# A change to a kernel

A Trainium2 kernel in raw Bass. Each change is traced through the code before it is run; then its result is given, and at the end why.

## The reference

~~~python
import numpy as np
import jax
import jax.numpy as jnp
def _softmax(x, axis=-1):
    return jax.nn.softmax(x, axis=axis)
def _gelu(x):
    return jax.nn.gelu(x, approximate=True)
def _silu(x):
    return jax.nn.silu(x)
def _sigmoid(x):
    return jax.nn.sigmoid(x)
def _layernorm(x, axis=-1, eps=1e-5):
    m = jnp.mean(x, axis=axis, keepdims=True)
    v = jnp.var(x, axis=axis, keepdims=True)
    return (x - m) / jnp.sqrt(v + eps)
def _scatter_add(tgt, idx, src, axis=0):
    return tgt.at[idx].add(src)
def _segment_sum(src, seg, n):
    return jax.ops.segment_sum(src, seg, n)
kernel_name = 'mk_adj_resnorm_d1_adj_256_fcae62'
def setup_inputs(seed: int = 0):
    np.random.seed(seed)
    _w = jnp.asarray
    def _rec_inputs():
        import jax
        import jax.numpy as jnp
        _gk = jax.random.key(seed)
        x = -0.0002928 + 1 * jax.random.normal(jax.random.fold_in(_gk, 1), (8, 2048, 256), jnp.float32)
        _a = jax.random.bernoulli(jax.random.fold_in(_gk, 2), 0.015625, (8, 2048, 2048))
        _a = jnp.logical_or(_a, jnp.swapaxes(_a, -1, -2))
        _a = jnp.logical_or(_a, jnp.eye(2048, dtype=bool))
        adj = _a.astype(jnp.int32)
        return x, adj
    x, adj = _rec_inputs()
    def _L0_gnn_setup():
        import jax, jax.numpy as jnp
        import numpy as np
        ALPHA = 0.2
        NEG_INF = -9000000000000000.0
        key = jax.random.key(seed)
        k1, k2, k3, k4 = jax.random.split(key, 4)
        B, N, D = (8, 2048, 256)
        h = jax.random.normal(k1, (B, N, D), dtype=jnp.float32)
        adj = jax.random.randint(k2, (B, N, N), 0, 2, dtype=jnp.int32)
        W = jax.random.normal(k3, (D, D), dtype=jnp.float32) * (1.0 / np.sqrt(D))
        a = jax.random.normal(k4, (2 * D, 1), dtype=jnp.float32) * 0.05
        return {'h': h, 'adj': adj, 'W': W, 'a': a}
    _L0_gnn_all = _L0_gnn_setup()
    _L0_gnn_in = {k: v for k, v in _L0_gnn_all.items() if k in ('W', 'a', )}
    del _L0_gnn_all
    return {
        "x": x,
        "adj": adj,
        "L0_gnn_W": _L0_gnn_in["W"],
        "L0_gnn_a": _L0_gnn_in["a"],
    }
def reference(x, adj, L0_gnn_W, L0_gnn_a):
    import jax
    import jax.numpy as jnp
    def _L0_gnn_ref(h, adj, W, a):
        import jax, jax.numpy as jnp
        import numpy as np
        ALPHA = 0.2
        NEG_INF = -9000000000000000.0
        Wh = jnp.einsum('bnd,od->bno', h, W)
        D = Wh.shape[-1]
        a1, a2 = (a[:D, 0], a[D:, 0])
        s1 = Wh @ a1
        s2 = Wh @ a2
        e = jax.nn.leaky_relu(s1[:, :, None] + s2[:, None, :], negative_slope=ALPHA)
        e = jnp.where(adj > 0, e, NEG_INF)
        attention = jax.nn.softmax(e, axis=-1)
        h_prime = jnp.einsum('bij,bjd->bid', attention, Wh)
        return h_prime
    x = _layernorm(x + _L0_gnn_ref(x, adj, L0_gnn_W, L0_gnn_a), axis=-1)
    return x
_drawn_inputs = setup_inputs
def setup_inputs(seed=0):
    import zlib
    import numpy as np
    out = dict(_drawn_inputs(seed))
    spreads = {}
    factors = {}
    for name, (base, spread) in spreads.items():
        noise = np.random.default_rng([zlib.crc32(name.encode()), seed]).standard_normal(out[name].shape)
        drawn = base * np.exp(spread * noise) if base else spread * noise
        out[name] = jnp.asarray(drawn.astype(out[name].dtype))
    for name, factor in factors.items():
        out[name] = (out[name] * factor).astype(out[name].dtype)
    return out
~~~

## The kernel

This version passes the check below. Parts that the changes do not touch are left out, as marked.

~~~python
import math
from contextlib import ExitStack
import concourse.bass as bass
from concourse import mybir
P = 128
ALPHA = 0.2
NEG_INF = -9.0e15
LN_EPS = 1e-5
SCORE_BOUND = 6.0
VAR_MIN, VAR_MAX = 1e-3, 256.0
XW_SCALE = 64.0
WH_SCALE = XW_SCALE * XW_SCALE
D_SCALE = 16.0
LOG_D = math.log(D_SCALE / WH_SCALE)
Q_SCALE = 64.0
LOG_Q = math.log(Q_SCALE)
Q_MIN = Q_SCALE * math.exp(-(1 - ALPHA) * SCORE_BOUND)
Q_MAX = Q_SCALE * math.exp((1 - ALPHA) * SCORE_BOUND)
ROUND_DOWN = 1 - 2.0 ** -11
ALU = mybir.AluOpType
ACT = mybir.ActivationFunctionType
F32 = mybir.dt.float32
# ... lines 23 to 27 left out
AX_X = mybir.AxisListType.X
QE, CE, DE = range(3)
NX = 3
S2, S1 = range(2)
class Count:
    def __init__(self):
        self.base, self.n = 0, 0
    def round(self, base):
        self.base, self.n = base, 0
    def add(self, k=1):
        self.n += k
        return self.base + self.n
def gat_kernel(nc, x, adj, W, a, out):
    B, N, D = x.shape
    KB = D // P
    NT = N // P
    R = 4
    GR = R * P
    GN = N // GR
    TQ = 4
    QC = TQ * P
    NM = NX + D
    D1 = D - 1
    PM = NX + D1
    NG = NM + 2
    STEPS = B * NT
    GROUPS = B * GN
    XS = 3
    XT = 3
    QD = 8
# ... lines 58 to 61 left out
    s1_dram = nc.dram_tensor("s1_rows", [GROUPS, GR], F32, kind="Internal").ap()
    with ExitStack() as ctx:
        def sb(name, shape, dt=F32):
            return ctx.enter_context(nc.sbuf_tensor(name, shape, dt))
        def psum(name, shape, dt=F32):
            return ctx.enter_context(nc.psum_tensor(name, shape, dt))
        def sem(name):
            return ctx.enter_context(nc.semaphore(name))
# ... lines 70 to 79 left out
        xr = sb("xr", [P, 2, R, D])
        wt_hl = sb("wt_hl", [P, 2, KB, PM], F16)
        xT = sb("xT", [P, XT, 2, KB, P], F16)
        yb = sb("yb", [P, 2, R, D])
# ... lines 84 to 87 left out
        rd = sb("rd", [P, 2])
        sums = sb("sums", [P, 2, R])
        nmu = sb("nmu", [P, 2, R])
        ssq = sb("ssq", [P, 2, R])
        ve = sb("ve", [P, 2, R])
        rs = sb("rs", [P, 2])
        nb = sb("nb", [P, 2])
# ... lines 95 to 100 left out
        consts = sb("consts", [P, 6])
# ... lines 102 to 106 left out
        st = sb("st", [P, 6])
        mv = sb("mv", [P, 2])
# ... lines 109 to 113 left out
        acc = [psum(f"acc{i}", [P, 512]) for i in range(2)]
# ... lines 115 to 137 left out
        xT_ps = sem("xT_ps")
        xT_hi_ok = sem("xT_hi_ok")
        xT_ok = sem("xT_ok")
        wt_hi_ok = sem("wt_hi_ok")
        wt_lo_ok = sem("wt_lo_ok")
        wh_ps = sem("wh_ps")
        ext_ok = sem("ext_ok")
        dj_ok = sem("dj_ok")
        hi_ok = sem("hi_ok")
        lo_ok = sem("lo_ok")
        acc_ps = sem("acc_ps")
        words_ok = sem("words_ok")
        y_ok = sem("y_ok")
        up_ok = sem("up_ok")
        z_ok = sem("z_ok")
        last_ok = sem("last_ok")
        wp_ok = sem("wp_ok")
        mean_ok = sem("mean_ok")
        var_ok = sem("var_ok")
        last_st = sem("last_st")
        last_mv = sem("last_mv")
        sq_ok = sem("sq_ok")
        rs_ok = sem("rs_ok")
        o_ok = sem("o_ok")
        ok_all = sem("ok_all")
        ok_all_chain = sem("ok_all_chain")
        ok_ps = sem("ok_ps")
        verdict_ok = sem("verdict_ok")
        checked = sem("checked")
        g_x_in = sem("g_x_in")
        g_xT_ps = sem("g_xT_ps")
        g_xT_ok = sem("g_xT_ok")
        g_wh_ps = sem("g_wh_ps")
        g_wh_ok = sem("g_wh_ok")
        g_s2_out = sem("g_s2_out")
        g_s2_in = sem("g_s2_in")
        g_adj_in = sem("g_adj_in")
        g_xr_in = sem("g_xr_in")
        g_mask_ok = sem("g_mask_ok")
        g_e_ok = sem("g_e_ok")
        g_p_ok = sem("g_p_ok")
        g_pT_ps = sem("g_pT_ps")
        g_pT_ok = sem("g_pT_ok")
# ... lines 181 to 186 left out
        g_chain = sem("g_chain")
        dve_chain = sem("dve_chain")
        pool_chain = sem("pool_chain")
        hi_chain = sem("hi_chain")
        U0, A0 = 2, 1
        wp = yb[:, 1].rearrange("p r d -> p (r d)")[:, 0:KB * PM].rearrange("p (k o) -> p k o", k=KB)
        g_x = xg[:, 0, 0]
        g_xT = s1r[:, 0, 0:KB * P].rearrange("p (k n) -> p k n", k=KB)
# ... lines 195 to 197 left out
        g_pT = w[:, 0].rearrange("p t q -> p (t q)")[:, 0:N].rearrange("p (t q) -> p t q", t=NT)
        g_xr, g_y, g_sq, g_out = xr[:, 0, 0], yb[:, 0, 0], yb[:, 0, 1], yb[:, 1, 0]
        g_ps_t = acc + [ps_c, ps_e]
        g_s2_dram = s1_dram.rearrange("(b g) c -> b (g c)", b=B)
        word_half = words[:].bitcast(F16).rearrange("p s (k h) -> p s k h", h=2)
        w_half = w[:].bitcast(F16).rearrange("p g t (i h) -> p g t h i", h=2)
        LOW, HIGH = 0, 1
# ... lines 205 to 209 left out
        HI, LO = 0, 1
        first_bank = [ps_c, ps_e]
        block = ctx.enter_context(nc.Block())
        class At:
            def __init__(self, b, gp, gpar, c, par):
                self.b, self.gp, self.gpar, self.c, self.par = b, gp, gpar, c, par
                self.G = b * GN + gp * 2 + gpar
                self.s = self.G * 4 + c
                self.after_first = self.s > 0
                self.proj = self.G + 4 < GROUPS
                self.xpose = self.s + 17 < STEPS
                self.s1_out = self.G < GROUPS - 3
                self.split = self.G < GROUPS - 1
                self.fold = c % 2 == 1 and self.s > 1 and self.s + 5 < STEPS
                self.mask = self.s + 7 < STEPS
        def row_home(r):
            return r // R % 2, r % R, r % 2
        def x_home(X):
            if X == XS:
                return xr[:, 1], x_first, 16
            slot, turn = (X, 1) if X < XS else ((X - 1) % XS, (X - 1) // XS + 1)
            return xg[:, slot], x_in[slot], turn * 16
        def wait(eng, s, value):
            if not isinstance(value, int) or value > 0:
                eng.wait_ge(s, value)
        def run(group):
            for g in range(GROUPS):
                group(g // GN, g % GN // 2, g % 2, g // GN % 2)
        @block.sync
        def _(sp):
# ... lines 240 to 242 left out
            def known(*values):
                for value in values:
                    if not isinstance(value, int):
                        sp.compute_val(value)
            def x_rows(X):
                return xf[bass.ds(X * GR, GR), :].rearrange("(c p) d -> p c d", p=P)
            def load_quad(X, c, masks):
                src = adjf[bass.ds(X * GR, GR), c * QC:(c + 1) * QC].rearrange("(p r) j -> p r j", r=R)
                known(src.offset * 4, masks)
                wait(sp, mask_ok, masks)
                sp.dma_start(adj_q[:, c], src).then_inc(adj_in[c], 16)
            def load_x(X):
                home, signal, _ = x_home(X)
                if X > XS:
                    sp.wait_ge(xT_ps, (X - (3 if X > 6 else 4)) * 4 + 4)
                sp.dma_start(home, x_rows(X)).then_inc(signal, 16)
            def load_residual(X):
                sp.dma_start(xr[:, X % 2], x_rows(X)).then_inc(xr_in[X % 2], 16)
            for X in range(4):
                load_x(X)
# ... lines 263 to 267 left out
            def group(b, gp, gpar, par):
                G = b * GN + gp * 2 + gpar
                if G + 6 < GROUPS:
                    load_x(G + 6)
                if -1 <= G < GROUPS - 2:
                    src = s1_dram[bass.ds(G + 2, 1), :].broadcast_to([P, GR])
                    wait(sp, s1_out[gpar], 32 * b + 16 * gp + 32)
                    wait(sp, w_ok, G * 4 + 4)
                    sp.dma_start(s1r[:, gpar], src).then_inc(s1_in[gpar], 16)
                for c in range(4):
                    X, slot = (G + 2, 3) if c == 0 else (G + 3, c - 1)
                    if 1 < X < GROUPS:
                        load_quad(X, slot, G * 4 + c + 8)
                    if c == 1 and 0 <= G < GROUPS - 1:
                        wait(sp, mean_ok, G * 4)
                        if G == 0:
                            sp.wait_ge(xT_ps, NT)
# ... lines 285 to 287 left out
            def general():
                with sp.Fori(0, B) as b:
                    with sp.Fori(0, NT) as t:
                        k = b * NT + t
                        rows = xf[bass.ds(k * P, P), :]
                        known(k + 1, rows.offset * 4)
                        sp.wait_ge(g_xT_ps, k + 1)
                        sp.dma_start(g_x, rows).then_inc(g_x_in, 16)
                    row = g_s2_dram[bass.ds(b, 1), :]
                    known((b + 1) * NT + 1, row.offset * 4)
                    sp.wait_ge(g_wh_ok, (b + 1) * NT + 1)
                    with nc.allow_non_contiguous_dma("one word of a partition and tile"):
                        sp.dma_start(row.rearrange("o (t p) -> p (o t)", p=P), g_wh[:, :, NM + S2]).then_inc(g_s2_out, 16)
                    known((b + 1) * 16)
                    sp.wait_ge(g_s2_out, (b + 1) * 16)
                    sp.dma_start(g_s2, row.broadcast_to([P, N])).then_inc(g_s2_in, 16)
                    with sp.Fori(0, NT) as t:
                        k = b * NT + t
                        rows, arows, orows = xf[bass.ds(k * P, P), :], adjf[bass.ds(k * P, P), :], outf[bass.ds(k * P, P), :]
                        known(k + 1, rows.offset * 4, arows.offset * 4, orows.offset * 4)
                        sp.wait_ge(g_mask_ok, k + 1)
                        sp.dma_start(g_adj, arows).then_inc(g_adj_in, 16)
                        sp.wait_ge(g_res_ok, k + 1)
                        sp.dma_start(g_xr, rows).then_inc(g_xr_in, 16)
                        sp.wait_ge(g_y_ok, k + 1)
                        sp.dma_start(orows, g_out).then_inc(g_stored, 16)
                sp.wait_ge(g_stored, B * NT * 16 + 16)
# ... lines 315 to 318 left out
        def _(pool):
            nc.gpsimd.memset(ident[:], 0.0).then_inc(ident_zero, 1)
            pool.wait_ge(ident_zero, 1)
            nc.gpsimd.affine_select(out=ident[:], in_=ident[:], compare_op=ALU.not_equal, fill=1.0, base=0,
                                    pattern=[[-1, P]], channel_multiplier=1).then_inc(ident_ok, 1)
            pool.wait_ge(consts_ok, 14)
            K = 2
            def four_words(X):
                wait(pool, ext_ok, X * 4 + 4)
                four = qc[:, bass.ds(X * 4, 4), :]
                nc.gpsimd.tensor_tensor(word_half[:, bass.ds(X * 4, 4), :, HIGH], four,
                                        down[:], ALU.mult).then_inc(hi_chain, 1)
                wait(pool, hi_chain, X + 1)
                nc.gpsimd.tensor_tensor(word_half[:, bass.ds(X * 4, 4), :, LOW], four,
                                        word_half[:, bass.ds(X * 4, 4), :, HIGH],
                                        ALU.subtract).then_inc(words_ok, 1)
            def group(b, gp, gpar, par):
                for c in range(4):
                    at = At(b, gp, gpar, c, par)
                    if c == 2 and at.proj:
                        four_words(at.G + 4)
                    slot, row, i = row_home(at.s)
                    s = at.s
                    if c == 0:
                        wait(pool, xr_in[slot], 32 * b + 16 * gp + 16)
                        wait(pool, stored[slot], 32 * b + 16 * gp + 16)
                        nc.gpsimd.tensor_tensor(yb[:, slot, :, D1:D], xr[:, slot, :, D1:D], zeros[:], ALU.add).then_inc(last_ok, 1)
                    if s == STEPS - 1:
                        last_row(slot, row, i)
                        return
                    wait(pool, y_ok, s + 1 + U0)
                    nc.gpsimd.tensor_tensor(tot[:, i:i + 1], sums[:, slot, row:row + 1], xr[:, slot, row, D1:D],
                                            ALU.add).then_inc(pool_chain, 1)
                    wait(pool, last_ok, at.G + 1)
                    wait(pool, pool_chain, s * K + 1)
                    nc.gpsimd.tensor_tensor(nmu[:, slot, row:row + 1], tot[:, i:i + 1], consts[:, 2:3],
                                            ALU.mult).then_inc(mean_ok, 1)
                    wait(pool, sq_ok, s + 1)
                    nc.gpsimd.tensor_scalar(ve[:, slot, row:row + 1], ssq[:, slot, row:row + 1], 1.0 / D, LN_EPS,
                                            ALU.mult, ALU.add).then_inc(var_ok, 1)
                    wait(pool, o_ok, s - 1)
                    wait(pool, var_ok, s + 1)
                    nc.gpsimd.tensor_tensor(rs[:, i:i + 1], ve[:, slot, row:row + 1], consts[:, 1:2], ALU.pow).then_inc(pool_chain, 1)
                    wait(pool, mean_ok, s + 1)
                    wait(pool, pool_chain, s * K + 2)
                    nc.gpsimd.tensor_tensor(nb[:, i:i + 1], nmu[:, slot, row:row + 1], rs[:, i:i + 1],
                                            ALU.mult).then_inc(rs_ok, 1)
            def last_row(slot, row, i):
                pool.wait_ge(last_mv, 1)
                nc.gpsimd.tensor_scalar(ve[:, slot, row:row + 1], mv[:, 1:2], 1.0, LN_EPS,
                                        ALU.mult, ALU.add).then_inc(var_ok, 1)
                pool.wait_ge(o_ok, STEPS - 2)
                nc.gpsimd.tensor_scalar(nmu[:, slot, row:row + 1], mv[:, 0:1], -1.0, 0.0,
                                        ALU.mult, ALU.add).then_inc(mean_ok, 1)
                pool.wait_ge(var_ok, STEPS)
                nc.gpsimd.tensor_tensor(rs[:, i:i + 1], ve[:, slot, row:row + 1], consts[:, 1:2], ALU.pow).then_inc(pool_chain, 1)
                pool.wait_ge(mean_ok, STEPS)
                pool.wait_ge(pool_chain, (STEPS - 1) * K + 1)
                nc.gpsimd.tensor_tensor(nb[:, i:i + 1], nmu[:, slot, row:row + 1], rs[:, i:i + 1],
                                        ALU.mult).then_inc(rs_ok, 1)
            for X in range(GN):
                four_words(X)
            run(group)
        @block.tensor
        def _(pe):
            pe.wait_ge(ident_ok, 1)
            pe.wait_ge(w_in, 32)
            for kb in range(KB):
                for ob in range(KB):
                    mm = pe.transpose(acc[0][:, kb * D + ob * P:kb * D + (ob + 1) * P],
                                      w_sb[:, ob, kb * P:(kb + 1) * P], ident[:])
            mm.then_inc(acc_ps, A0)
            for kb in range(KB):
                for ob in range(KB):
                    mm = pe.matmul(acc[1][:, 2 * kb:2 * kb + 2], w_sb[:, ob, kb * P:(kb + 1) * P],
                                   a_sb[:, :, ob], start=(ob == 0), stop=(ob == KB - 1))
            mm.then_inc(wt_ps, 1)
            PARTS = ((0, 0), (1, 0), (0, 1))
            def x_tile(n):
                home, signal, value = x_home(n // R)
                if n % R == 0:
                    pe.wait_ge(signal, value)
                for kb in range(KB):
                    mm = pe.transpose(ps_x[n % 2][:, kb * P:(kb + 1) * P], home[:, n % R, kb * P:(kb + 1) * P], ident[:])
                mm.then_inc(xT_ps, 1)
            def project(n):
                i = n % 2
                for kb in range(KB):
                    for xp, wp in PARTS:
                        mm = pe.matmul(ps_w[i][:, 0:PM], xT[:, n % XT, xp, kb, :], wt_hl[:, wp, kb, :],
                                       start=(kb == 0 and xp + wp == 0), stop=(kb == KB - 1 and wp == 1))
                mm.then_inc(wh_ps, 1)
            def aggregate(c, gpar, par, tiles):
                for t in tiles:
                    rows, vt = slice(c * P, (c + 1) * P), v[:, par, t].rearrange("p k d -> p (k d)")
                    pe.matmul(acc[c % 2][:], w_half[:, gpar, t, HIGH, rows], vt, start=(t == 0), stop=False)
                    mm = pe.matmul(acc[c % 2][:, 0:D], w_half[:, gpar, t, LOW, rows], vt[:, 0:D],
                                   start=False, stop=(t == NT - 1))
                return mm
            def code_pair(pair, half, unpacked):
                if pair == QD // 2:
                    pe.wait_ge(w_ok, QD - 1)
                wait(pe, code_ok, pair - QD // 2 + 1)
                wait(pe, edges_ok, unpacked - QD)
                for i in range(2):
                    mm = pe.transpose(ps_c[:, (half * 2 + i) * P:(half * 2 + i + 1) * P],
                                      code[:, half, i * P:(i + 1) * P].bitcast(F32), ident[:])
                mm.then_inc(codeT_ps, 1)
            def first_edges(q):
                pe.wait_ge(mask_ok, q + 1)
                wait(pe, w_ok, q - 1)
                for j in range(TQ):
                    mm = pe.transpose(first_bank[q % 2][:, j * P:(j + 1) * P],
                                      mask[:, (q % TQ * TQ + j) * P:(q % TQ * TQ + j + 1) * P], ident[:])
                mm.then_inc(first_ps, 1)
            def first_batch():
                x_tile(0)
                x_tile(1)
                pe.wait_ge(wt_lo_ok, 1)
                for n in range(NT):
                    pe.wait_ge(xT_ok, n + 1)
                    if n + 2 <= NT:
                        x_tile(n + 2)
                    wait(pe, lo_ok, n - 1)
                    project(n)
                    if n in (3, 4, 9, 13):
                        first_edges((3, 4, 9, 13).index(n))
                    if n == 5:
                        pe.wait_ge(words_ok, 1)
                        for i in range(TQ):
                            mm = pe.transpose(acc[0][:, i * P:(i + 1) * P], words[:, i, 0:1].broadcast_to([P, P]), ident[:])
                        mm.then_inc(row_ps, 1)
            first_batch()
            def group(b, gp, gpar, par):
                for c in range(4):
                    at = At(b, gp, gpar, c, par)
                    s, G, n, m = at.s, at.G, at.s + 16, at.s + 4
                    if G == 0:
                        first_edges(s + 4)
                    if at.split and c % 2 == 0 and s > 2:
                        code_pair(G * 2 + 2 + c // 2, c // 2, m)
                    if at.xpose or at.proj:
                        pe.wait_ge(xT_ok, n + 1)
                    if at.xpose:
                        x_tile(n + 1)
                    if at.proj:
                        pe.wait_ge(lo_ok, n - 1)
                        project(n)
                    wait(pe, z_ok, s - 1)
                    for q in range(4):
                        if c == 0:
                            pe.wait_ge(w_ok, G * 4 + q + 1)
                            pe.wait_ge(lo_ok, b * NT + q * TQ + TQ)
                        mm = aggregate(c, gpar, par, range(q * TQ, q * TQ + TQ))
                    mm.then_inc(acc_ps, 1)
            run(group)
            pe.wait_ge(ok_all, 1)
            pe.matmul(ps_w[0][:, 0:1], ones[:], all_ok[:, 2:3], start=True, stop=True).then_inc(ok_ps, 1)
            def general():
                with pe.Fori(0, B) as b:
                    with pe.Fori(0, NT) as t:
                        k = b * NT + t
                        pe.wait_ge(g_x_in, (k + 1) * 16)
                        for kb in range(KB):
                            mm = pe.transpose(ps_x[0][:, kb * P:(kb + 1) * P], g_x[:, kb * P:(kb + 1) * P], ident[:])
                        mm.then_inc(g_xT_ps, 1)
                        pe.wait_ge(g_xT_ok, k + 1)
                        pe.wait_ge(g_wh_ok, k + 1)
                        for kb in range(KB):
                            mm = pe.matmul(ps_w[0][:, 0:NG], g_xT[:, kb, :], wt[:, kb, :],
                                           start=(kb == 0), stop=(kb == KB - 1))
                        mm.then_inc(g_wh_ps, 1)
                    with pe.Fori(0, NT) as t:
                        k = b * NT + t
                        pe.wait_ge(g_p_ok, k + 1)
                        for j in range(NT):
                            mm = pe.transpose(g_ps_t[j // TQ][:, j % TQ * P:(j % TQ + 1) * P],
                                              g_e[:, j * P:(j + 1) * P], ident[:])
                        mm.then_inc(g_pT_ps, 1)
                        pe.wait_ge(g_pT_ok, k + 1)
                        pe.wait_ge(g_res_ok, k + 1)
                        for j in range(NT):
                            mm = pe.matmul(ps_x[0][:, 0:D], g_pT[:, j, :], g_wh[:, j, NX:NM],
                                           start=(j == 0), stop=(j == NT - 1))
                        mm.then_inc(g_o_ps, 1)
            pe.wait_ge(verdict_ok, 1)
            with pe.If(pe.value_load(verdict[0:1, 0:1], min_val=0, max_val=1) != 0):
                general()
        @block.scalar
        def _(act):
# ... lines 509 to 516 left out
            def x_high(n):
                act.wait_ge(xT_ps, n + 1)
                wait(act, wh_ps, n - XT + 1)
                nc.scalar.activation(xT[:, n % XT, 0], ps_x[n % 2][:, 0:KB * P].rearrange("p (k o) -> p k o", k=KB),
                                     ACT.Copy, scale=XW_SCALE).then_inc(xT_hi_ok, 1)
            def values(n):
                i, bank = n % 2, ps_w[n % 2]
                act.wait_ge(wh_ps, n + 1)
                wait(act, lo_ok, n - 1)
                nc.scalar.activation(dj[:, i:i + 1], bank[:, DE:DE + 1], ACT.Exp,
                                     scale=1 / WH_SCALE, bias=consts[:, 3:4]).then_inc(dj_ok, 1)
                nc.scalar.activation(qc[:, n], bank[:, QE:CE + 1],
                                     ACT.Exp, scale=1 / WH_SCALE, bias=consts[:, 4:5]).then_inc(ext_ok, 1)
                act.wait_ge(dj_ok, n + 1)
                nc.scalar.activation(v[:, n // NT % 2, n % NT, HI], bank[:, NX:NX + D], ACT.Identity,
                                     scale=dj[:, i:i + 1]).then_inc(hi_ok, 1)
            def store_row(X):
                act.wait_ge(words_ok, X + 1)
                with nc.allow_non_contiguous_dma("512 words"):
                    act.dma_start(s1_dram[bass.ds(X, 1), :].rearrange("o (c p) -> p (o c)", p=P),
                                  words[:, bass.ds(X * 4, 4), 0]).then_inc(s1_out[X % 2], 16)
            def mask_quad(q):
                slot = q % TQ
                act.wait_ge(adj_in[slot], (q // TQ + 1) * 16)
                if q < QD + TQ:
                    wait(act, first_ps, q - TQ + 1)
                else:
                    act.wait_ge(code_ok, (q - TQ - QD) // 2 + 1)
                act.wait_ge(mask_ok, q)
                nc.scalar.activation(
                    bytes_of[:, slot * QC * R:(slot + 1) * QC * R].rearrange("p (j r) -> p r j", r=R),
                    adj_q[:, slot], ACT.Sign, bias=consts[:, 5:6]).then_inc(mask_ok, 1)
            x_high(0)
            act.wait_ge(wt_ok, 1)
            act.wait_ge(wp_ok, 1)
            nc.scalar.activation(wt_hl[:, 0], wp, ACT.Copy, scale=XW_SCALE).then_inc(wt_hi_ok, 1)
            x_high(1)
            def upper_half(r):
                act.wait_ge(acc_ps, r + 1 + A0)
                wait(act, z_ok, r)
                nc.scalar.activation(upper[:], acc[r % 2][:, D:2 * D], ACT.Copy).then_inc(up_ok, 1)
            def squares(r):
                slot, row, i = row_home(r)
                act.wait_ge(mean_ok, r + 1)
                wait(act, sq_ok, r)
                nc.scalar.activation(sq[:], yb[:, slot, row], ACT.Square, bias=nmu[:, slot, row:row + 1],
                                     accum_out=ssq[:, slot, row:row + 1]).then_inc(sq_ok, 1)
            def store_rows(r, lo, hi):
                slot = r // R % 2
                act.dma_start(outf[bass.ds((r + lo) * P, (hi - lo) * P), :].rearrange("(c p) d -> p c d", p=P),
                              yb[:, slot, lo:hi]).then_inc(stored[slot], 16)
            def normalise(r):
                slot, row, i = row_home(r)
                act.wait_ge(rs_ok, r + 1)
                nc.scalar.activation(yb[:, slot, row], yb[:, slot, row], ACT.Identity,
                                     bias=nb[:, i:i + 1], scale=rs[:, i:i + 1]).then_inc(o_ok, 1)
                if row == 3:
                    act.wait_ge(o_ok, r + 1)
                    if r == STEPS - 1:
                        store_rows(r - 3, 3, R)
                    else:
                        store_rows(r - 3, 0, R)
            def first_batch():
                for n in range(NT):
                    if n + 2 <= NT:
                        x_high(n + 2)
                    values(n)
                    if n == 5:
                        act.wait_ge(row_ps, 1)
                        nc.scalar.activation(s1r[:, 0], acc[0][:], ACT.Copy).then_inc(s1_in[0], 16)
                    if n in (10, 13):
                        store_row((10, 13).index(n) + 1)
                    if n in (5, 8, 12):
                        mask_quad((5, 8, 12).index(n) + 2)
                mask_quad(5)
                mask_quad(6)
            first_batch()
            def group(b, gp, gpar, par):
                for c in range(4):
                    at = At(b, gp, gpar, c, par)
                    s, n = at.s, at.s + 16
                    if s > 0:
                        upper_half(s - 1)
                    if at.xpose:
                        x_high(n + 1)
                    if c == 1 and at.s1_out:
                        wait(act, s1_in[1 - gpar], 32 * b + 16 * gp + 16 * ((gpar + 1) // 2) + 16)
                        store_row(at.G + 3)
                    if at.proj:
                        values(n)
                    if at.mask:
                        mask_quad(s + 7)
                    if s > 1:
                        normalise(s - 2)
                    if s > 0:
                        squares(s - 1)
            run(group)
            upper_half(STEPS - 1)
            normalise(STEPS - 2)
            act.wait_ge(o_ok, STEPS - 1)
            store_rows(STEPS - R, 0, R - 1)
            normalise(STEPS - 1)
            act.wait_ge(stored[0], GROUPS // 2 * 16 + 16)
            act.wait_ge(stored[1], GROUPS // 2 * 16 + 32)
            def general():
                with act.Fori(0, B * NT) as k:
                    act.wait_ge(g_e_ok, k + 1)
                    nc.scalar.activation(g_e, g_e, ACT.Exp, bias=g_st[:, 1:2],
                                         accum_out=g_st[:, 2:3]).then_inc(g_p_ok, 1)
                    act.wait_ge(g_var_ok, k + 1)
                    nc.scalar.activation(g_st[:, 12:13], g_st[:, 11:12], ACT.Sqrt).then_inc(g_std_ok, 1)
            act.wait_ge(verdict_ok, 1)
            with act.If(act.value_load(verdict[0:1, 0:1], min_val=0, max_val=1) != 0):
                general()
        @block.vector
        def _(dve):
            nc.vector.memset(consts[:, 0:1], LN_EPS).then_inc(consts_ok, 1)
            nc.vector.memset(consts[:, 1:2], -0.5).then_inc(consts_ok, 1)
            nc.vector.memset(consts[:, 2:3], -1.0 / D).then_inc(consts_ok, 1)
            nc.vector.memset(consts[:, 3:4], LOG_D).then_inc(consts_ok, 1)
            nc.vector.memset(consts[:, 4:5], LOG_Q).then_inc(consts_ok, 1)
            nc.vector.memset(down[:], ROUND_DOWN).then_inc(consts_ok, 1)
            nc.vector.memset(zeros[:], 0.0).then_inc(consts_ok, 1)
            nc.vector.memset(consts[:, 5:6], -0.5).then_inc(consts_ok, 1)
            nc.vector.memset(bits[:, 0:1].bitcast(U8), 1).then_inc(consts_ok, 1)
            for k in range(1, 4):
# ... lines 643 to 646 left out
            nc.vector.memset(spare[:, 1:2], 0.0).then_inc(stored[1], 16)
            nc.vector.memset(spare[:, 2:3], 0.0).then_inc(y_ok, U0)
            nc.vector.memset(spare[:, 4:5], 0.0).then_inc(s1_out[0], 16)
            chain = Count()
            def link(ins):
                ins.then_inc(dve_chain, 1)
                return chain.add()
            def x_low(n):
                dve.wait_ge(xT_hi_ok, n + 1)
                nc.vector.scalar_tensor_tensor(out=xT[:, n % XT, 1],
                                               in0=ps_x[n % 2][:, 0:KB * P].rearrange("p (k o) -> p k o", k=KB),
                                               scalar=XW_SCALE, in1=xT[:, n % XT, 0],
                                               op0=ALU.mult, op1=ALU.subtract).then_inc(xT_ok, 1)
            def value_low(n):
                i, vt = n % 2, v[:, n // NT % 2, n % NT]
                dve.wait_ge(hi_ok, n + 1)
                nc.vector.scalar_tensor_tensor(out=vt[:, LO], in0=ps_w[i][:, NX:NX + D],
                                               scalar=dj[:, i:i + 1], in1=vt[:, HI],
                                               op0=ALU.mult, op1=ALU.subtract).then_inc(lo_ok, 1)
            dve.wait_ge(wt_ok, 1)
            nc.vector.tensor_scalar(wp[:, :, 0:NX], wt[:, :, 0:NX], 1.0, None, ALU.mult)
# ... lines 668 to 672 left out
            nc.vector.scalar_tensor_tensor(out=wt_hl[:, 1], in0=wp, scalar=XW_SCALE, in1=wt_hl[:, 0],
                                           op0=ALU.mult, op1=ALU.subtract).then_inc(wt_lo_ok, 1)
            x_low(1)
            class Finish:
                def __init__(self, at, back=1):
                    last = at.c - back
                    self.on = at.after_first
                    self.slot, self.c = (at.gpar, last) if last >= 0 else (1 - at.gpar, 3)
                    self.at, self.k, self.i = at, at.s - back + 1, self.c % 2
                def halves(self):
                    dve.wait_ge(up_ok, self.k)
                    nc.vector.tensor_tensor(z[:], acc[self.i][:, 0:D], upper[:], ALU.add).then_inc(z_ok, 1)
                def divisor(self):
                    dve.wait_ge(z_ok, self.k)
                    self.rd = link(nc.vector.reciprocal(rd[:, self.i:self.i + 1], z[:, D1:D]))
                def residual(self):
                    i, at = self.i, self.at
                    if self.c == 0:
                        wait(dve, xr_in[self.slot], 32 * at.b + 16 * at.gp + 16)
                        wait(dve, stored[self.slot], 32 * at.b + 16 * at.gp + 16)
                    wait(dve, dve_chain, self.rd)
                    nc.vector.scalar_tensor_tensor(out=yb[:, self.slot, self.c, 0:D1], in0=z[:, 0:D1],
                                                   scalar=rd[:, i:i + 1], in1=xr[:, self.slot, self.c, 0:D1],
                                                   op0=ALU.mult, op1=ALU.add,
                                                   accum_out=sums[:, self.slot, self.c:self.c + 1]).then_inc(y_ok, 1)
            def check(r):
                slot, row, i = row_home(r)
                if row < 3:
                    return
                dve.wait_ge(var_ok, r + 1)
                nc.vector.scalar_tensor_tensor(out=ok[:, 0], in0=ve[:, slot], scalar=VAR_MIN, in1=ok[:, 0],
                                               op0=ALU.is_gt, op1=ALU.mult).then_inc(checked, 1)
                nc.vector.scalar_tensor_tensor(out=ok[:, 1], in0=ve[:, slot], scalar=VAR_MAX, in1=ok[:, 1],
                                               op0=ALU.is_lt, op1=ALU.mult).then_inc(checked, 1)
            def first_mask(slot):
                dve.wait_ge(adj_in[slot], 16)
                nc.vector.tensor_scalar(
                    bytes_of[:, slot * QC * R:(slot + 1) * QC * R].rearrange("p (j r) -> p r j", r=R),
                    adj_q[:, slot], 0, 1.0, ALU.is_gt, ALU.mult).then_inc(mask_ok, 1)
            def fold(pair, half):
                wait(dve, mask_ok, pair * 2 + 2)
                nc.vector.scalar_tensor_tensor(out=quarters[:, half, 0::2], in0=quarters[:, half, 1::2],
                                               scalar=bits[:, 1:2], in1=quarters[:, half, 0::2],
                                               op0=ALU.logical_shift_left, op1=ALU.bitwise_or).then_inc(folded, 1)
            def pack(pair, half):
                wait(dve, folded, pair + 1 - QD // 2)
                wait(dve, codeT_ps, pair - 1 - QD // 2)
                nc.vector.scalar_tensor_tensor(out=code[:, half], in0=quarters[:, half, 2],
                                               scalar=bits[:, 2:3], in1=quarters[:, half, 0],
                                               op0=ALU.logical_shift_left, op1=ALU.bitwise_or).then_inc(code_ok, 1)
            def unpack(c, pair, m):
                wait(dve, codeT_ps, pair + 1 - QD // 2)
                wait(dve, w_ok, m)
                for i in range(2):
                    k = c % 2 * 2 + i
                    if k == 0:
                        last = nc.vector.tensor_scalar(edge_words[:, i], codeT[:, c // 2], bits[:, 0:1], None,
                                                       ALU.bitwise_and)
                    else:
                        last = nc.vector.tensor_scalar(edge_words[:, i], codeT[:, c // 2], bits[:, k:k + 1], bits[:, 0:1],
                                                       ALU.logical_shift_right, ALU.bitwise_and)
                last.then_inc(edges_ok, 1)
# ... lines 735 to 747 left out
            def first_weights(q):
                dve.wait_ge(s1_in[0], 16)
                weights(q, q, 0, 0)
            def first_batch():
                first_mask(0)
                for n in range(NT):
                    quad = (5, 8, 12, 15).index(n) if n in (5, 8, 12, 15) else None
                    if n + 2 <= NT:
                        x_low(n + 2)
                    value_low(n)
                    if quad is not None:
                        first_weights(quad)
                    if n == 1:
                        first_mask(1)
            first_batch()
            def scores():
                flat = [in_range[:, i].rearrange("p s c -> p (s c)") for i in range(2)]
                nc.vector.memset(ones[:], 1.0).then_inc(ok_all_chain, 1)
                nc.vector.tensor_scalar(in_range[:, 0], qc[:], Q_MAX, None, ALU.is_lt).then_inc(ok_all_chain, 1)
                dve.wait_ge(ok_all_chain, 2)
                nc.vector.scalar_tensor_tensor(out=in_range[:, 1], in0=qc[:], scalar=Q_MIN, in1=in_range[:, 0],
                                               op0=ALU.is_gt, op1=ALU.mult).then_inc(ok_all_chain, 1)
                dve.wait_ge(ok_all_chain, 3)
                nc.vector.tensor_reduce(all_ok[:, 0:1], flat[1], AX_X, ALU.min).then_inc(ok_all_chain, 1)
            def group(b, gp, gpar, par):
                for c in range(4):
                    at = At(b, gp, gpar, c, par)
                    s, n, m = at.s, at.s + 16, at.s + 4
                    rows = Finish(at)
                    if s == STEPS - 2:
                        scores()
                    pair = at.G * 2 + (c + 5) // 2
                    if at.fold:
                        fold(pair, pair % 2)
                    if rows.on:
                        rows.halves()
                    if at.xpose:
                        x_low(n + 1)
                    if rows.on:
                        rows.divisor()
                    if at.fold:
                        pack(pair, pair % 2)
                    if rows.on:
                        rows.residual()
                    if at.split and m >= QD:
                        unpack(c, at.G * 2 + 2 + c // 2, m)
                    if s > 2:
                        check(s - 3)
                    if at.split:
                        if c == 0:
                            wait(dve, s1_in[1 - gpar], 32 * b + 16 * gp + 16 * ((gpar + 1) // 2) + 16)
                        weights(c, m, 1 - gpar, (at.G + 1) // GN * GN)
                    if at.proj:
                        value_low(n)
            run(group)
            rows = Finish(At(B - 1, 1, 1, 3, 1), back=0)
            rows.halves()
            rows.divisor()
            rows.residual()
            dve.wait_ge(y_ok, STEPS + U0)
            dve.wait_ge(last_ok, GROUPS)
            nc.vector.bn_stats(st[:], yb[:, rows.slot, rows.c]).then_inc(last_st, 1)
            dve.wait_ge(last_st, 1)
            nc.vector.bn_aggr(mv[:], st[:]).then_inc(last_mv, 1)
            check(STEPS - 1)
            dve.wait_ge(checked, 2 * GROUPS)
            nc.vector.tensor_reduce(all_ok[:, 1:2], ok[:].rearrange("p k r -> p (k r)"), AX_X, ALU.min)\
              .then_inc(ok_all_chain, 1)
            dve.wait_ge(ok_all_chain, 5)
            nc.vector.tensor_tensor(all_ok[:, 2:3], all_ok[:, 0:1], all_ok[:, 1:2], ALU.mult).then_inc(ok_all, 1)
            dve.wait_ge(ok_ps, 1)
            nc.vector.tensor_scalar(verdict[:], ps_w[0][:, 0:1], P - 0.5, None, ALU.is_lt).then_inc(verdict_ok, 1)
            def general():
                CH = 11
                for i in range(2):
                    dve.wait_ge(stored[i], GROUPS // 2 * 16 + 16 + 16 * i)
                for i, free in enumerate((g_xT_ps, g_wh_ok, g_mask_ok, g_res_ok)):
                    nc.vector.memset(g_st[:, i:i + 1], 0.0).then_inc(free, 1)
                nc.vector.memset(g_st[:, 4:5], 0.0).then_inc(g_stored, 16)
                with dve.Fori(0, B) as b:
                    with dve.Fori(0, NT) as t:
                        k = b * NT + t
                        dve.wait_ge(g_xT_ps, k + 2)
                        nc.vector.tensor_copy(g_xT, ps_x[0][:, 0:KB * P].rearrange("p (k o) -> p k o", k=KB))\
                          .then_inc(g_xT_ok, 1)
                        dve.wait_ge(g_wh_ps, k + 1)
                        nc.vector.tensor_copy(g_wh[:, bass.ds(t, 1), :].rearrange("p o d -> p (o d)"), ps_w[0][:, 0:NG])\
                          .then_inc(g_wh_ok, 1)
                    with dve.Fori(0, NT) as t:
                        k = b * NT + t
                        n = [0]
                        def link(ins):
                            n[0] += 1
                            ins.then_inc(g_chain, 1)
                            dve.wait_ge(g_chain, k * CH + n[0])
                        s1 = g_wh[:, bass.ds(t, 1), NM + S1:NM + S1 + 1].rearrange("p o d -> p (o d)")
                        dve.wait_ge(g_adj_in, (k + 1) * 16)
                        dve.wait_ge(g_s2_in, (b + 1) * 16)
                        nc.vector.tensor_scalar(g_m, g_adj, 0, None, ALU.is_gt).then_inc(g_mask_ok, 1)
                        link(nc.vector.tensor_scalar(g_e, g_s2, s1, None, ALU.add))
                        link(nc.vector.scalar_tensor_tensor(out=g_e, in0=g_e, scalar=ALPHA, in1=g_e,
                                                            op0=ALU.mult, op1=ALU.max))
                        dve.wait_ge(g_mask_ok, k + 2)
                        link(nc.vector.tensor_tensor(g_e, g_e, g_m, ALU.mult))
                        link(nc.vector.tensor_scalar(g_m, g_m, -1.0, -NEG_INF, ALU.add, ALU.mult))
                        link(nc.vector.tensor_tensor(g_e, g_e, g_m, ALU.add))
                        link(nc.vector.tensor_reduce(g_st[:, 0:1], g_e, AX_X, ALU.max))
                        nc.vector.tensor_scalar(g_st[:, 1:2], g_st[:, 0:1], -1.0, None, ALU.mult).then_inc(g_e_ok, 1)
                        dve.wait_ge(g_pT_ps, k + 1)
                        for j in range(NT // TQ):
                            cp = nc.vector.tensor_copy(g_pT[:, j * TQ:(j + 1) * TQ].rearrange("p t q -> p (t q)"),
                                                       g_ps_t[j][:])
                        cp.then_inc(g_pT_ok, 1)
                        dve.wait_ge(g_p_ok, k + 1)
                        link(nc.vector.reciprocal(g_st[:, 3:4], g_st[:, 2:3]))
                        dve.wait_ge(g_o_ps, k + 1)
                        dve.wait_ge(g_xr_in, (k + 1) * 16)
                        nc.vector.scalar_tensor_tensor(out=g_y, in0=ps_x[0][:, 0:D], scalar=g_st[:, 3:4], in1=g_xr,
                                                       op0=ALU.mult, op1=ALU.add, accum_out=g_st[:, 4:5])\
                          .then_inc(g_res_ok, 1)
                        dve.wait_ge(g_res_ok, k + 2)
                        link(nc.vector.tensor_scalar(g_st[:, 10:11], g_st[:, 4:5], 1.0 / D, None, ALU.mult))
                        link(nc.vector.tensor_scalar(g_y, g_y, g_st[:, 10:11], None, ALU.subtract))
                        link(nc.vector.scalar_tensor_tensor(out=g_sq, in0=g_y, scalar=1.0 / D, in1=g_y,
                                                            op0=ALU.mult, op1=ALU.mult, accum_out=g_st[:, 5:6]))
                        nc.vector.tensor_scalar(g_st[:, 11:12], g_st[:, 5:6], LN_EPS, None, ALU.add).then_inc(g_var_ok, 1)
                        dve.wait_ge(g_std_ok, k + 1)
                        link(nc.vector.reciprocal(g_st[:, 13:14], g_st[:, 12:13]))
                        dve.wait_ge(g_stored, k * 16 + 16)
                        nc.vector.tensor_scalar(g_out, g_y, g_st[:, 13:14], None, ALU.mult).then_inc(g_y_ok, 1)
                        assert n[0] == CH, n
            dve.wait_ge(verdict_ok, 1)
            with dve.If(dve.value_load(verdict[0:1, 0:1], min_val=0, max_val=1) != 0):
                general()
_INS = ["x", "adj", "L0_gnn_W", "L0_gnn_a"]
def kernel(**inputs):
# ... lines 884 to 889 left out
    for name in _INS:
        arr = _np.ascontiguousarray(inputs[name])
        arrays[f"in_{name}"] = arr
        args.append(nc.dram_tensor(f"in_{name}", arr.shape, _mybir.dt.from_np(arr.dtype), kind="ExternalInput").ap())
    y = nc.dram_tensor("out_y", arrays["in_x"].shape, F32, kind="ExternalOutput").ap()
# ... lines 895 to 898 left out
~~~

## The check

Each version is built for the chip and then run in the instruction-level simulator with its race detector on. The run must end, and the outputs must be finite and agree with the reference within bounds. A version can fail by a data race, a semaphore race, a deadlock, NaN or inf, wrong values, a read of memory that it has not written, or a refusal by the build. The simulator fills memory that was never written with NaN and refuses most reads of bytes that still belong to an earlier tile.

## Change 1, to the kernel above

~~~diff
--- before.py
+++ after.py
@@ -368,14 +368,8 @@
                 nc.gpsimd.tensor_scalar(ve[:, slot, row:row + 1], mv[:, 1:2], 1.0, LN_EPS,
                                         ALU.mult, ALU.add).then_inc(var_ok, 1)
                 pool.wait_ge(o_ok, STEPS - 2)
-                nc.gpsimd.tensor_scalar(nmu[:, slot, row:row + 1], mv[:, 0:1], -1.0, 0.0,
-                                        ALU.mult, ALU.add).then_inc(mean_ok, 1)
                 pool.wait_ge(var_ok, STEPS)
-                nc.gpsimd.tensor_tensor(rs[:, i:i + 1], ve[:, slot, row:row + 1], consts[:, 1:2], ALU.pow).then_inc(pool_chain, 1)
-                pool.wait_ge(mean_ok, STEPS)
-                pool.wait_ge(pool_chain, (STEPS - 1) * K + 1)
-                nc.gpsimd.tensor_tensor(nb[:, i:i + 1], nmu[:, slot, row:row + 1], rs[:, i:i + 1],
-                                        ALU.mult).then_inc(rs_ok, 1)
+                nc.gpsimd.tensor_tensor(rs[:, i:i + 1], ve[:, slot, row:row + 1], consts[:, 1:2], ALU.pow).then_inc(rs_ok, 1)
             for X in range(GN):
                 four_words(X)
             run(group)
@@ -414,6 +408,14 @@
                     pe.matmul(acc[c % 2][:], w_half[:, gpar, t, HIGH, rows], vt, start=(t == 0), stop=False)
                     mm = pe.matmul(acc[c % 2][:, 0:D], w_half[:, gpar, t, LOW, rows], vt[:, 0:D],
                                    start=False, stop=(t == NT - 1))
+                return mm
+            def aggregate_last(c, gpar, par):
+                for t in range(NT):
+                    rows = slice(c * P, (c + 1) * P)
+                    for half, part in ((HIGH, HI), (HIGH, LO), (LOW, HI)):
+                        mm = pe.matmul(acc[c % 2][:, 0:D], w_half[:, gpar, t, half, rows], v[:, par, t, part],
+                                       start=(t == 0 and half == HIGH and part == HI),
+                                       stop=(t == NT - 1 and half == LOW))
                 return mm
             def code_pair(pair, half, unpacked):
                 if pair == QD // 2:
@@ -465,6 +467,9 @@
                         pe.wait_ge(lo_ok, n - 1)
                         project(n)
                     wait(pe, z_ok, s - 1)
+                    if s == STEPS - 1:
+                        aggregate_last(c, gpar, par).then_inc(acc_ps, 1)
+                        return
                     for q in range(4):
                         if c == 0:
                             pe.wait_ge(w_ok, G * 4 + q + 1)
@@ -572,10 +577,7 @@
                                      bias=nb[:, i:i + 1], scale=rs[:, i:i + 1]).then_inc(o_ok, 1)
                 if row == 3:
                     act.wait_ge(o_ok, r + 1)
-                    if r == STEPS - 1:
-                        store_rows(r - 3, 3, R)
-                    else:
-                        store_rows(r - 3, 0, R)
+                    store_rows(r - 3, 0, R)
             def first_batch():
                 for n in range(NT):
                     if n + 2 <= NT:
@@ -611,11 +613,11 @@
                     if s > 0:
                         squares(s - 1)
             run(group)
-            upper_half(STEPS - 1)
             normalise(STEPS - 2)
             act.wait_ge(o_ok, STEPS - 1)
             store_rows(STEPS - R, 0, R - 1)
-            normalise(STEPS - 1)
+            act.wait_ge(o_ok, STEPS)
+            store_rows(STEPS - R, R - 1, R)
             act.wait_ge(stored[0], GROUPS // 2 * 16 + 16)
             act.wait_ge(stored[1], GROUPS // 2 * 16 + 32)
             def general():
@@ -800,15 +802,20 @@
                     if at.proj:
                         value_low(n)
             run(group)
-            rows = Finish(At(B - 1, 1, 1, 3, 1), back=0)
-            rows.halves()
-            rows.divisor()
-            rows.residual()
+            slot, row, i = row_home(STEPS - 1)
+            y = yb[:, slot, row]
+            dve.wait_ge(acc_ps, STEPS + A0)
+            rd_ok = link(nc.vector.reciprocal(rd[:, i:i + 1], acc[i][:, D1:D]))
+            dve.wait_ge(dve_chain, rd_ok)
+            nc.vector.scalar_tensor_tensor(out=yb[:, slot, row, 0:D1], in0=acc[i][:, 0:D1], scalar=rd[:, i:i + 1],
+                                           in1=xr[:, slot, row, 0:D1], op0=ALU.mult, op1=ALU.add).then_inc(y_ok, 1)
             dve.wait_ge(y_ok, STEPS + U0)
             dve.wait_ge(last_ok, GROUPS)
-            nc.vector.bn_stats(st[:], yb[:, rows.slot, rows.c]).then_inc(last_st, 1)
+            nc.vector.bn_stats(st[:], y).then_inc(last_st, 1)
             dve.wait_ge(last_st, 1)
             nc.vector.bn_aggr(mv[:], st[:]).then_inc(last_mv, 1)
+            dve.wait_ge(rs_ok, STEPS)
+            nc.vector.tensor_scalar(y, y, mv[:, 0:1], rs[:, i:i + 1], ALU.subtract, ALU.mult).then_inc(o_ok, 1)
             check(STEPS - 1)
             dve.wait_ge(checked, 2 * GROUPS)
             nc.vector.tensor_reduce(all_ok[:, 1:2], ok[:].rearrange("p k r -> p (k r)"), AX_X, ALU.min)\
~~~

### Trace

**Step 1, the hunks.**
- Pool `last_row`: drops the `nmu`, `nb`, `mean_ok` and final `pool_chain` work. The `pow` into `rs[:, i]` now carries `rs_ok`.
- PE adds `aggregate_last`: three 256-column products per tile into `acc[c % 2][:, 0:D]`.
- PE `group`: at `s == STEPS - 1` it calls `aggregate_last`, increments `acc_ps` and returns.
- ACT `normalise`: the special store for the last row goes.
- ACT tail: `upper_half(STEPS - 1)` and `normalise(STEPS - 1)` go. It now waits `o_ok` at STEPS and stores row 3.
- DVE tail: reads `acc[1]` directly, writes `rd`, `yb`, `st`, `mv`, then normalises `y` in place and increments `o_ok`.

**Step 2, sizes.** B=8, N=2048, D=256 give NT=16, STEPS=128, GROUPS=32. Row 127 has slot 31 % 2 = 1, row 3, i = 1. The old `Finish(..., back=0)` gave slot 1, c 3, i 1. The homes agree.

**Step 3, PE values.** Does the new sum equal the old one? The old code put HIGH·[HI|LO] in 512 columns, added LOW·HI to the lower 256, and DVE added the halves. The new triples (HIGH,HI), (HIGH,LO), (LOW,HI) put the same three products into columns 0:256. `start` is true only for t=0 with the first triple, `stop` only for t=15 with LOW. For t=0 the second triple has `start` false, so it adds where the first set the bits. At t=7 all three add. One group is open in that bank, so the zero-region clear harms nothing. Column 255, the divisor, receives HI and LO as `z` did.

**Step 4, PE waits.** Is bank `acc[1]` free? Its last user was tile 125. `wait(pe, z_ok, s - 1)` is 126, so `halves` of tile 125 is complete, and that waited `up_ok` 126 from ACT's read. The `w_ok` and `lo_ok` waits were made at c=0 of group 31 for all four quads, and they still stand at c=3. The early `return` comes after x_tile/project, both off at the end. `acc_ps` reaches 128 + A0 = 129 on the last matmul, which DVE's `dve.wait_ge(acc_ps, STEPS + A0)` needs. TensorE matmuls complete in program order.

**Step 5, DVE tail operands.** The reciprocal reads PSUM `acc[1][:, 255:256]` and writes SBUF. The next instruction waits `dve_chain` at that link, which closes the read of `rd`. Its tensors are `acc[1]` and `xr[:,1,3]`, so only one is from PSUM. ACT no longer reads `acc[1]`, so there is no bank conflict with it. `xr[:,1]` was awaited by DVE when row 124 was finished. `sums[:,1,3]` is no longer written for row 127, and `last_row` never reads it.
`y_ok` reaches 128 + U0, and `last_ok` 32 covers column 255. `bn_stats` then `bn_aggr` are chained by `last_st`. The in-place `tensor_scalar` takes `mv[:, 0:1]` and `rs`; the latter is written as fp32 like its neighbours. (y − mean)·rs is the wanted result.

**Step 6, Pool.** `var_ok` gets 127 plus one, and `pool.wait_ge(var_ok, STEPS)` closes the read of `ve`. The write of `rs[:, 1]` needs `normalise(125)` finished: `pool.wait_ge(o_ok, STEPS - 2)` is 126, and rows 0..125 make 126 increments. The DVE increment cannot help to meet it, because it follows `rs_ok` 128, which comes after this wait. `rs_ok` has 127 earlier increments and this one. The largest remaining `mean_ok` wait is ACT's `squares(126)` at 127, which is supplied. No deadlock follows from the dropped increment.

**Step 7, `o_ok` on ACT.** The semaphore was raised by ACT alone; now DVE raises it too. The tail reads `normalise(STEPS - 2)`, `act.wait_ge(o_ok, STEPS - 1)`, `store_rows(STEPS - R, 0, R - 1)`. The wait at 127 is meant for rows 0..126. Can DVE's increment replace that of row 126?
DVE's comes after `dve.wait_ge(rs_ok, STEPS)`. Pool reaches `rs_ok` 128 after `last_mv`, `o_ok` ≥ 126 and `var_ok` 128. The `o_ok` part covers row 125 only.
`normalise(126)` waits for `rs_ok` 127, an earlier Pool increment, but nothing on Pool or DVE waits for its completion. PE's last gate is `z_ok` 126, `acc_ps` comes from PE, and `last_ok` and `y_ok` are Pool and DVE. `squares(126)` is ahead of it on ACT and gives only `sq_ok` 127.
So this order is permitted: `o_ok` = 126, ACT's activation on row 126 still running, DVE finishes row 127, `o_ok` = 127. ACT then issues the DMA of `yb[:, 1, 0:3]` while `yb[:, 1, 2]` is being written. The ACT queue does not save it: the old code waited for completion before the DMA.

**Step 8, does a later line close it?** `act.wait_ge(o_ok, STEPS)` needs all 128, but it stands after the first store and guards only row 3. `check(127)` and the verdict come later still. In ordinary timing the matmuls of tile 127 and the statistics chain make DVE late, so values would probably be right; that timing is not an ordering.

**Step 9, remaining places.** `normalise` with row == 3 still occurs for rows 3, 7, ..., 123, and the removed branch was only for 127. `stored[1]` receives 15 whole-group stores, two tail stores and the initial 16: 15·16 + 32 + 16 = 288, equal to 16·16 + 32. `general` still starts after both `stored` totals. Nothing in ACT's tail blocks DVE's `o_ok` increment here, so no cycle appears.

**Step 10, weighing.** Arithmetic, PSUM use and counts close. What stays open is the wait for `o_ok` at 127, which either ACT's increment for row 126 or DVE's for row 127 can satisfy, the two being unordered. This holds in the dependence graph whatever the usual timing. The forecast is a semaphore race at that wait; the unordered access to `yb[:, 1, 2]` is its consequence.

Verdict before the run: it fails with a semaphore race (chance of passing: 8 in 100).

### Result

The version failed with a semaphore race.

~~~text
SemaphoreRace: DVE (I-14614) increments semaphore 153:o_ok from 127 to 128 and is not ordered after Activation (I-11525)'s wait for it >= 127, which can be met by Activation (I-11523) (incremented it to 127) and also by this update: on hardware the wait may pass after either.
~~~

## Trying a fix

Step 7 found this fault: DVE (I-14614), raising o_ok from 127 to 128, can stand in for Activation (I-11523), row 126. A repair must order DVE's increment after that one; a wait before the in-place `tensor_scalar` does so and keeps the shortened tail.

~~~diff
--- before.py
+++ after.py
@@ -816,4 +816,5 @@
             nc.vector.bn_aggr(mv[:], st[:]).then_inc(last_mv, 1)
             dve.wait_ge(rs_ok, STEPS)
+            dve.wait_ge(o_ok, STEPS - 1)
             nc.vector.tensor_scalar(y, y, mv[:, 0:1], rs[:, i:i + 1], ALU.subtract, ALU.mult).then_inc(o_ok, 1)
             check(STEPS - 1)
~~~

DVE now raises `o_ok` only after the 127 increments that ACT's wait counts, so that wait cannot pass on row 127. The new wait could deadlock only if `normalise(STEPS - 2)` depended on the DVE tail; it needs `rs_ok` 127, whose inputs come from group work. No total changes. The remaining risk is a fault that the first report hid, such as an unordered operand in the rewritten tail; the counts and homes read clean. Chance of passing: 93 in 100.

The patched version passed the check.

The run confirms the cure in the simulator (not on a chip): `o_ok` 127 again implies row 126. "A repair must order DVE's increment after that one" is too strong: a semaphore of row 127's own would also do. The patch keeps the change, but gives up the overlap of ScalarE's row 126 with the in-place `tensor_scalar`. Raising Pool's `o_ok` wait in `last_row` to `STEPS - 1` is another place, not run.

## Why change 1 failed

The rule comes from the message and the semaphore's semantics: an increment that a wait does not count is safe when it is ordered after that wait, or after the increments that the wait counts. Before the change ScalarE alone raised `o_ok`, so its order supplied both.

A chip could be harmed: `store_rows(STEPS - R, 0, R - 1)` could send `yb[:, 1, 2]` while it is being written. The PSUM page of the Trainium skill ties completion to the producing instruction's own increment. That order was not run.

The trace in hindsight. The forecast of the trace was right. Step 7 decided it, by asking which increments can meet the wait for 127 and following the last `rs_ok` back to a gate of only `o_ok` 126. Step 8 rightly found that the wait for STEPS stands after the first store. Recounted: 15·16 + 32 + 16 = 288 for `stored[1]`. The patched version's pass settles, for the simulator, the doubts about `aggregate_last`, the direct reads of `acc[1]`, the dropped `mean_ok` increment and the last row's values. No second fault showed. Step 8's view of usual timing was not run on a chip.

To carry over. When the last trip of a loop moves to another engine but keeps incrementing the loop's counting semaphore, check each wait below the final count: the new increment must be ordered after that wait or after the increments that it counts, or it can stand in for an earlier trip's.
